# Type one-hot construction moved from the Vector engine to the Scalar engine, one-hot buffers and matmuls narrowed to 86 relation types

A Trainium2 kernel in raw Bass, reviewed for correctness before it was run.

## The reference

~~~python
import numpy as np
import jax
import jax.numpy as jnp
def _softmax(x, axis=-1):
    return jax.nn.softmax(x, axis=axis)
def _gelu(x):
    return jax.nn.gelu(x, approximate=True)
def _silu(x):
    return jax.nn.silu(x)
def _sigmoid(x):
    return jax.nn.sigmoid(x)
def _layernorm(x, axis=-1, eps=1e-05):
    m = jnp.mean(x, axis=axis, keepdims=True)
    v = jnp.var(x, axis=axis, keepdims=True)
    return (x - m) / jnp.sqrt(v + eps)
def _scatter_add(tgt, idx, src, axis=0):
    return tgt.at[idx].add(src)
def _segment_sum(src, seg, n):
    return jax.ops.segment_sum(src, seg, n)
kernel_name = 'mk_gnn_resnorm_d2_gnn_r8_7613c3'
def setup_inputs(seed: int=0):
    np.random.seed(seed)
    _w = jnp.asarray
    def _rec_inputs():
        import jax
        import jax.numpy as jnp
        _gk = jax.random.key(seed)
        x = -0.0009044 + 1 * jax.random.normal(jax.random.fold_in(_gk, 1), (12500, 32), jnp.float32)
        _s = jax.random.randint(jax.random.fold_in(_gk, 2), (100000,), 0, 12500, jnp.int32)
        _d = jax.random.randint(jax.random.fold_in(_gk, 3), (100000,), 0, 12500, jnp.int32)
        _loop = jnp.arange(12500, dtype=jnp.int32)
        src = jnp.concatenate([_s, _d, _loop])
        dst = jnp.concatenate([_d, _s, _loop])
        _o = jnp.argsort(dst, stable=True)
        src = src[_o]
        dst = dst[_o]
        edge_attr_32 = 0.000196303 + 1.00016 * jax.random.normal(jax.random.fold_in(_gk, 12), (212500, 32), jnp.float32)
        edge_type_86 = jax.random.randint(jax.random.fold_in(_gk, 14), (212500,), 0, 86, jnp.int32)
        return (x, src, dst, edge_attr_32, edge_type_86)
    x, src, dst, edge_attr_32, edge_type_86 = _rec_inputs()
    def _L0_gnn_setup():
        import jax, jax.numpy as jnp
        import numpy as np
        N_NODES = 6250
        N_EDGES = 100000
        X_DIM = 32
        E_DIM = 32
        HID = 64
        OUT = 32
        key = jax.random.key(seed)
        ks = jax.random.split(key, 6)
        x = jax.random.normal(ks[0], (N_NODES, X_DIM), dtype=jnp.float32)
        edge_index = jax.random.randint(ks[1], (2, N_EDGES), 0, N_NODES, dtype=jnp.int64)
        edge_attr = jax.random.normal(ks[2], (N_EDGES, E_DIM), dtype=jnp.float32)
        in_dim = 2 * X_DIM + E_DIM
        W1 = jax.random.normal(ks[3], (in_dim, HID), dtype=jnp.float32) * (1.0 / np.sqrt(in_dim))
        b1 = jnp.zeros((HID,), dtype=jnp.float32)
        W2 = jax.random.normal(ks[4], (HID, OUT), dtype=jnp.float32) * (1.0 / np.sqrt(HID))
        b2 = jnp.zeros((OUT,), dtype=jnp.float32)
        return {'x': x, 'edge_index': edge_index, 'edge_attr': edge_attr, 'W1': W1, 'b1': b1, 'W2': W2, 'b2': b2}
    _L0_gnn_all = _L0_gnn_setup()
    _L0_gnn_in = {k: v for k, v in _L0_gnn_all.items() if k in ('W1', 'b1', 'W2', 'b2')}
    del _L0_gnn_all
    def _L1_gnn_setup():
        import jax, jax.numpy as jnp
        import numpy as np
        N_NODES = 6250
        N_EDGES = 100000
        INP_DIM = 32
        OUT_DIM = 32
        ATTN_DIM = 32
        NUM_RELS = 86
        NUM_BASES = 16
        GAMMA = 0.0
        key = jax.random.key(seed)
        ks = jax.random.split(key, 12)
        return {'h': jax.random.normal(ks[0], (N_NODES, INP_DIM), jnp.float32), 'weight': jax.random.normal(ks[1], (NUM_BASES, INP_DIM, OUT_DIM), jnp.float32), 'w_comp': jax.random.normal(ks[2], (NUM_RELS, NUM_BASES), jnp.float32), 'self_loop_weight': jax.random.normal(ks[3], (INP_DIM, OUT_DIM), jnp.float32), 'A1_w': jax.random.normal(ks[4], (ATTN_DIM, INP_DIM), jnp.float32), 'A1_b': jax.random.normal(ks[5], (ATTN_DIM,), jnp.float32), 'A2_w': jax.random.normal(ks[6], (ATTN_DIM, INP_DIM), jnp.float32), 'A2_b': jax.random.normal(ks[7], (ATTN_DIM,), jnp.float32), 'rel_emb': jax.random.normal(ks[8], (NUM_RELS, ATTN_DIM), jnp.float32), 'src': jax.random.randint(ks[9], (N_EDGES,), 0, N_NODES, jnp.int32), 'dst': jax.random.randint(ks[10], (N_EDGES,), 0, N_NODES, jnp.int32), 'etype': jax.random.randint(ks[11], (N_EDGES,), 0, NUM_RELS, jnp.int32)}
    _L1_gnn_all = _L1_gnn_setup()
    _L1_gnn_in = {k: v for k, v in _L1_gnn_all.items() if k in ('weight', 'w_comp', 'self_loop_weight', 'A1_w', 'A1_b', 'A2_w', 'A2_b', 'rel_emb')}
    del _L1_gnn_all
    return {'x': x, 'src': src, 'dst': dst, 'edge_attr_32': edge_attr_32, 'edge_type_86': edge_type_86, 'L0_gnn_W1': _L0_gnn_in['W1'], 'L0_gnn_b1': _L0_gnn_in['b1'], 'L0_gnn_W2': _L0_gnn_in['W2'], 'L0_gnn_b2': _L0_gnn_in['b2'], 'L1_gnn_weight': _L1_gnn_in['weight'], 'L1_gnn_w_comp': _L1_gnn_in['w_comp'], 'L1_gnn_self_loop_weight': _L1_gnn_in['self_loop_weight'], 'L1_gnn_A1_w': _L1_gnn_in['A1_w'], 'L1_gnn_A1_b': _L1_gnn_in['A1_b'], 'L1_gnn_A2_w': _L1_gnn_in['A2_w'], 'L1_gnn_A2_b': _L1_gnn_in['A2_b'], 'L1_gnn_rel_emb': _L1_gnn_in['rel_emb']}
def reference(x, src, dst, edge_attr_32, edge_type_86, L0_gnn_W1, L0_gnn_b1, L0_gnn_W2, L0_gnn_b2, L1_gnn_weight, L1_gnn_w_comp, L1_gnn_self_loop_weight, L1_gnn_A1_w, L1_gnn_A1_b, L1_gnn_A2_w, L1_gnn_A2_b, L1_gnn_rel_emb):
    import jax
    import jax.numpy as jnp
    def _L0_gnn_ref(x, edge_index, edge_attr, W1, b1, W2, b2):
        import jax, jax.numpy as jnp
        import numpy as np
        N_NODES = 6250
        N_EDGES = 100000
        X_DIM = 32
        E_DIM = 32
        HID = 64
        OUT = 32
        num_nodes = x.shape[0]
        rol, col = (edge_index[0], edge_index[1])
        e_feat = jnp.concatenate([x[rol], x[col], edge_attr], axis=-1)
        h = jax.nn.relu(e_feat @ W1 + b1)
        v = h @ W2 + b2
        x_cand = jax.ops.segment_max(v, col, num_segments=num_nodes)
        return jnp.maximum(x_cand, x[:, -v.shape[-1]:])
    def _L1_gnn_ref(h, weight, w_comp, self_loop_weight, A1_w, A1_b, A2_w, A2_b, rel_emb, src, dst, etype):
        import jax, jax.numpy as jnp
        import numpy as np
        N_NODES = 6250
        N_EDGES = 100000
        INP_DIM = 32
        OUT_DIM = 32
        ATTN_DIM = 32
        NUM_RELS = 86
        NUM_BASES = 16
        GAMMA = 0.0
        E = src.shape[0]
        N = h.shape[0]
        x = h[src]
        y = h[dst]
        c = w_comp[etype]
        xb = jnp.einsum('ei,bio->ebo', x, weight)
        msg = jnp.einsum('eb,ebo->eo', c, xb)
        x_hat = x @ A1_w.T + A1_b
        y_hat = y @ A2_w.T + A2_b + rel_emb[etype]
        scale = jnp.sqrt(jnp.asarray(INP_DIM, h.dtype))
        a = jnp.tanh(jax.nn.relu(jnp.sum(x_hat * y_hat, axis=-1) / scale))
        a = jnp.where(a > GAMMA, a, jnp.zeros_like(a))
        nei = jax.ops.segment_sum(a[:, None] * msg, dst, num_segments=N)
        last_e = jax.ops.segment_max(jnp.arange(E, dtype=jnp.int32), dst, num_segments=N)
        last_e = jnp.clip(last_e, 0, E - 1)
        curr = h[src[last_e]] @ self_loop_weight
        in_deg = jax.ops.segment_sum(jnp.ones((E,), h.dtype), dst, num_segments=N)
        h_new = jnp.where((in_deg > 0)[:, None], nei + curr, jnp.zeros_like(nei))
        return jax.nn.relu(h_new)
    edge_index = jnp.stack([src, dst])
    x = _layernorm(x + _L0_gnn_ref(x, edge_index, edge_attr_32, L0_gnn_W1, L0_gnn_b1, L0_gnn_W2, L0_gnn_b2), axis=-1)
    x = _layernorm(x + _L1_gnn_ref(x, L1_gnn_weight, L1_gnn_w_comp, L1_gnn_self_loop_weight, L1_gnn_A1_w, L1_gnn_A1_b, L1_gnn_A2_w, L1_gnn_A2_b, L1_gnn_rel_emb, src, dst, edge_type_86), axis=-1)
    return x
_drawn_inputs = setup_inputs
def setup_inputs(seed=0):
    import zlib
    import numpy as np
    out = dict(_drawn_inputs(seed))
    spreads = {'L0_gnn_b1': (0.0, 0.1), 'L0_gnn_b2': (0.0, 0.1)}
    factors = {}
    for name, (base, spread) in spreads.items():
        noise = np.random.default_rng([zlib.crc32(name.encode()), seed]).standard_normal(out[name].shape)
        drawn = base * np.exp(spread * noise) if base else spread * noise
        out[name] = jnp.asarray(drawn.astype(out[name].dtype))
    for name, factor in factors.items():
        out[name] = (out[name] * factor).astype(out[name].dtype)
    return out
~~~

## The kernel before

This version passed the check below.

Parts that the change does not touch are left out, as marked.

~~~python
from contextlib import ExitStack
import numpy as np
import concourse.bass as bass
from concourse import mybir
P = 128
N_NODES, N_EDGES = 12500, 212500
F = 32
HID = 64
BASES = 16
STREAMS = 4
LEN = 512
TILES = LEN // P
SLOTS = STREAMS * TILES
STEPS = -(-N_EDGES // (STREAMS * LEN))
STEPS += -STEPS % 8
STREAM = STEPS * LEN
EDGES = STREAMS * STREAM
ROW = EDGES // P
NODE_COLS = -(-N_NODES // P)
NODES = P * NODE_COLS
CHUNK = 14
CHUNKS = NODE_COLS // CHUNK
GROUPS = [(a, min(a + 4, CHUNK)) for a in range(0, CHUNK, 4)]
SHIFT = 16384
SEARCH = 11
SEARCHES = (NODE_COLS + 1) // SEARCH
EARLY_COLS = 5 * SEARCH - 1
COUNTS_ALONE = 8
HALVES = [(0, 1024), (1024, ROW)]
PARTS = 3
KCH = BASES // 4
BIG = 3.0e38
EPS = 1e-5
PRE = 8
AHEAD = 4
HOT = 3
HOTS = (2, 3, 3, 3)
EARLY1 = 2
EARLY_TILES = EARLY1 * SLOTS - 4
FIRST_HOT1 = 6
LAST_HOT1 = STEPS - 2
FEW_HOT = STEPS - 5
PIECES = {1: (2, 4), 2: (5, 8), 3: (7, 12)}
HOTS1 = (1,)
PIECES1 = {1: (0, 0, 6, 11, 11, 16, 21)}
PICK = 14
CLASSES = NODES // (PICK * P)
HOT_COLS = STEPS * HOT
CLASS_COLS = HOT_COLS + EARLY_TILES
C_BANK = [(2, 3, 6)[n % 3] for n in range(SLOTS - 1)] + [3]
C_FREE = [max(m for m in range(-SLOTS, n) if C_BANK[m % SLOTS] == C_BANK[n]) + 1 for n in range(SLOTS)]
G_BUFS = 8
IN_FLIGHT = 3
BURST = 4
STEP_WORK = 26
PICK_WORK = PARTS * CLASSES
SLACK0 = 120
SLACK1 = 3
ZERO = 2 * ROW
N_ZERO = EDGES * F // (P * ZERO)
LATE = 2 * STREAMS * LEN + G_BUFS * LEN + 2 * STREAMS * LEN
LATE = max(LATE, ZERO + 3 * ROW + ROW + 1 + (NODE_COLS + 1) * P // 2)
fp32, fp16, bf16, i32 = mybir.dt.float32, mybir.dt.float16, mybir.dt.bfloat16, mybir.dt.int32
ALU = mybir.AluOpType
ACT = mybir.ActivationFunctionType
AX = mybir.AxisListType
# ... lines 67 to 112 left out
def build(nc, t):
    ctx = ExitStack()
    with ctx:
        def sb(name, shape, dt=fp32):
            return ctx.enter_context(nc.sbuf_tensor(name, shape, dt))
        def dram(name, shape, dt=fp32):
            return nc.dram_tensor(name, shape, dt, kind="Internal").ap()
        def sem(name):
            return ctx.enter_context(nc.semaphore(name))
        keep_dram = dram("keep_dram", [EDGES], bf16)
        type_dram = dram("type_dram", [EDGES], bf16)
        spread = dram("spread", [EDGES + NODES, F])
        max_rows = dram("max_rows", [EDGES, F])
        sum_rows = dram("sum_rows", [EDGES, 2 * F])
        h_dram = dram("h_dram", [NODES, F])
        xs_dram = [dram(f"xs_dram{u}", [P, LEN]) for u in range(2)]
        y_dram = dram("y_dram", [NODES, F])
        class_dram = dram("class_dram", [STEPS * HOT * P], fp16)
        early_dram = dram("early_dram", [EARLY_TILES * P], fp16)
        onehot_dram = dram("onehot_dram", [STEPS * P, STREAMS * LEN], bf16)
        hot_dram = dram("hot_dram", [STEPS * P, max(HOTS1) * CLASSES * P], bf16)
        ident = sb("ident", [P, P])
        w1 = sb("w1", [P, 3, P])
        w2 = sb("w2", [P, 2, HID])
        b1 = sb("b1", [P, 1])
        b2 = sb("b2", [P, F])
        a1w = sb("a1w", [P, P])
        a1b = sb("a1b", [P, 1])
        a2w = sb("a2w", [P, P])
        a2b = sb("a2b", [P, F])
        self_w = sb("self_w", [P, P])
        basis = sb("basis", [P, KCH, F])
        ones_blk = sb("ones_blk", [P, P])
        sel = sb("sel", [P, 2 * KCH, P], bf16)
        rel = sb("rel", [P, F + BASES])
        rest = sb("rest", [P, F + BASES])
        rest2 = sb("rest2", [P, F + BASES])
        rel_parts = sb("rel_parts", [P, PARTS, F + BASES], bf16)
        comp_lhs = sb("comp_lhs", [P, 64], bf16)
        row_id = sb("row_id", [P, 1])
        node_half = sb("node_half", [P, NODE_COLS + 1])
        spare_id = sb("spare_id", [P, NODE_COLS])
# ... lines 155 to 162 left out
        type_i = early[:, 2 * ROW:3 * ROW].bitcast(i32)
        keep_b = early[:, 3 * ROW:3 * ROW + ROW // 2].bitcast(bf16)
        type_b = early[:, 3 * ROW + ROW // 2:4 * ROW].bitcast(bf16)
        sel_f = early[:, 4 * ROW:4 * ROW + 2 * KCH * P].rearrange("p (k n) -> p k n", n=P)
        head = sb("head", [P, 1], i32)
# ... lines 168 to 202 left out
        xg1 = rows_in[:, 0:2 * SLOTS * F].rearrange("p (u k f) -> p u k f", u=2, f=F)
        xs = rows_in[:, 2 * SLOTS * F:2 * SLOTS * F + 2 * LEN].rearrange("p (u n) -> p u n", u=2)
        hot1_room = rows_in[:, 2 * SLOTS * F + 2 * LEN:].bitcast(bf16)
        def hot1(s):
            n = hot1_count(s.at)
            start = s.slot(2) * max(HOTS1) * CLASSES * P
            return hot1_room[:, start:start + n * CLASSES * P].rearrange("p (c t n) -> p c t n", c=CLASSES, t=n)
        ea = sb("ea", [P, 2, LEN])
        sp_in = sb("sp_in", [P, 2, SLOTS, F])
        keep = sb("keep", [P, 4, LEN], bf16)
        fresh = sb("fresh", [P, 2, LEN], bf16)
        xt = sb("xt", [P, 2, LEN])
        dt_ = sb("dt_", [P, 2, LEN])
        hid = sb("hid", [P, 2, 2, LEN])
        scan = sb("scan", [P, 2, LEN])
        hot_f, div_f = (hid[:, :, :, :].rearrange("p u q n -> p (u q n)")[:, 2 * CLASS_COLS * k:2 * CLASS_COLS * (k + 1)]
                        for k in range(2))
        over, hot_i, div_i = (tile[:, :, :].rearrange("p u n -> p (u n)")[:, 0:2 * CLASS_COLS]
                              for tile in (xt, scan, dt_))
        hot_i, div_i = hot_i.bitcast(i32), div_i.bitcast(i32)
        class_no = over.bitcast(fp16)[:, 0:CLASS_COLS]
        out0 = sb("out0", [P, 2, SLOTS, F])
        late = sb("late", [P, LATE])
        at = [0]
        def part(n):
            at[0] += n
            return late[:, at[0] - n:at[0]]
        x4 = part(2 * STREAMS * LEN).rearrange("p (u g n) -> p u g n", u=2, g=STREAMS)
        prod = part(G_BUFS * LEN).rearrange("p (b n) -> p b n", b=G_BUFS)
        types = part(STREAMS * LEN).bitcast(bf16).rearrange("p (u g n) -> p u g n", u=2, g=STREAMS)
        onehot = part(STREAMS * LEN).bitcast(bf16).rearrange("p (u g n) -> p u g n", u=2, g=STREAMS)
        out1_all = early[:, 3 * NODE_COLS * F - 4 * SLOTS * 2 * F:].rearrange("p (u k f) -> p u k f", u=4, k=SLOTS)
        out1 = [out1_all[:, (u + 1) % 4] for u in range(4)]
        at[0] = 0
        zero = part(ZERO)
        lift = part(ROW)
        lift_parts = part(ROW + 1).bitcast(bf16).rearrange("p (c n) -> p c n", c=2)
        below = part((NODE_COLS + 1) * P // 2).bitcast(bf16).rearrange("p (t n) -> p t n", n=P)
        counted = part(ROW).bitcast(bf16).rearrange("p (u n) -> p u n", u=2)
        block_i = part(ROW).bitcast(i32)
        at[0] = 0
        class_in = part(HOT * P).bitcast(fp16).rearrange("p (u t n) -> p u t n", u=2, t=HOT)
        picks = part(2 * PICK * F).rearrange("p (u f h) -> p u f h", u=2, h=PICK)
        half_hot = CLASSES * HOT * P // 2
        class_hot = [room[:, 0:half_hot].bitcast(bf16).rearrange("p (c t n) -> p c t n", t=HOT, c=CLASSES)
                     for room in (block_i.bitcast(fp32), lift)]
        x_parts = early[:, 0:PARTS * NODE_COLS * F // 2].bitcast(bf16).rearrange(
            "p (c q n) -> p c q n", c=CLASSES, q=PARTS)
        x_rest = node_b[:, :, :].rearrange("p t f -> p (t f)"), node_c[:, :, :].rearrange("p t f -> p (t f)")
        at[0] = 2 * STREAMS * LEN
        h_rest = part(2 * PICK * F).rearrange("p (k n) -> p k n", k=2)
        early_in = part(TILES * P).bitcast(fp16).rearrange("p (u j n) -> p u j n", u=2, j=TILES)
        early_hot = part(CLASSES * P).bitcast(bf16).rearrange("p (u c n) -> p u c n", u=2, c=CLASSES)
        early_picks = part(2 * PICK * F).rearrange("p (u f h) -> p u f h", u=2, h=PICK)
        at[0] = (2 * STREAMS + G_BUFS + 2 * STREAMS) * LEN
        h_low = part(NODE_COLS * F // 2).bitcast(bf16).rearrange("p (c n) -> p c n", c=CLASSES)
        picks1 = part(max(HOTS1) * PICK * F).rearrange("p (t f h) -> p t f h", f=F, h=PICK)
# ... lines 260 to 264 left out
        def lanes_last(tile):
            return tile.rearrange("p (f k) -> p k f", f=F)
        comp = sb("comp", [P, 2, 2, LEN], bf16)
        query, score = (hid[:, 0, k, :] for k in range(2))
        weight = xt
        node_t = hid[:, 1, 1, :]
        psum = ctx.enter_context(nc.psum_tensor("psum", [P, 8, 512], fp32))
# ... lines 272 to 274 left out
        hot_bank = [bank[6 + u][:, 0:PICK * F] for u in range(2)]
        hot_bank1 = [bank[5][:, 0:PICK * F]]
        def hot1_bank(s, t):
            return hot_bank1[t - hot1_count(s.at)]
        lane_v = lane[:, 0:HOT_COLS].rearrange("p (s t) -> p s t", t=HOT)
        early_bank = [bank[2 + u][:, 0:PICK * F] for u in range(2)]
        loaded = sem("loaded")
        heads_in = sem("heads_in")
        search_in = sem("search_in")
        edges_in = sem("edges_in")
        filled = sem("filled")
        zeroed = sem("zeroed")
        parted = sem("parted")
        prepared = sem("prepared")
        prep_out = sem("prep_out")
        lifted = sem("lifted")
        below_ready = sem("below_ready")
        fetched = [sem(f"fetched{u}") for u in range(2)]
        dve_counted = sem("dve_counted")
        act_counted = sem("act_counted")
        rows_read = sem("rows_read")
        placed = sem("placed")
        x_spread = sem("x_spread")
        ends_in = sem("ends_in")
        ends_out = sem("ends_out")
        dve_done = sem("dve_done")
        rows_got = [sem(f"rows_got{c}") for c in range(CHUNKS)]
        border_in = [sem(f"border_in{n}") for n in range(2)]
        centred = sem("centred")
        squared = sem("squared")
        var_ready = sem("var_ready")
        dev_ready = sem("dev_ready")
        node_ready = sem("node_ready")
        turned = sem("turned")
        turned_sb = sem("turned_sb")
        mapped = sem("mapped")
        y_ready = sem("y_ready")
        picked = sem("picked")
        added = sem("added")
        h_out = sem("h_out")
        y_out = sem("y_out")
        y_spread = sem("y_spread")
        result_out = sem("result_out")
        idx_in = [[sem(f"idx_in{n}_{u}") for u in range((PRE, 2)[n])] for n in range(2)]
        ea_in = [sem(f"ea_in{u}") for u in range(2)]
        types_in = [sem(f"types_in{u}") for u in range(2)]
        spread_in = [[sem(f"spread_in{n}_{u}") for u in range(2)] for n in range(2)]
        keep_in = [[sem(f"keep_in{n}_{u}") for u in range(4)] for n in range(2)]
        gathered = [[sem(f"gathered{n}_{u}") for u in range((PRE, 2)[n])] for n in range(2)]
        stored = [[sem(f"stored{n}_{u}") for u in range((2, 4)[n])] for n in range(2)]
        x_turned = [sem(f"x_turned{n}") for n in range(2)]
        x_ready = [sem(f"x_ready{n}") for n in range(2)]
        s_turned = [sem(f"s_turned{n}") for n in range(2)]
        d_ready = [sem(f"d_ready{n}") for n in range(2)]
        scanned = [sem(f"scanned{n}") for n in range(2)]
        o_turned = [sem(f"o_turned{n}") for n in range(2)]
        o_ready = [sem(f"o_ready{n}") for n in range(2)]
        fresh_ready = sem("fresh_ready")
        hid_done = sem("hid_done")
        relu_done = sem("relu_done")
        v_done = sem("v_done")
        onehot_ready = sem("onehot_ready")
        onehot_out = [sem(f"onehot_out{u}") for u in range(2)]
        onehot_in = [sem(f"onehot_in{u}") for u in range(2)]
        comp_done = sem("comp_done")
# ... lines 340 to 376 left out
        N_CONST = 16
        N_SEARCH = 8
# ... lines 379 to 403 left out
        def wait_step(eng, s, semaphore, each=1, lag=0, more=0):
            wait_count(eng, s, semaphore, (s.at - lag + 1) * each + more)
        found = [psum[:, 4 * u:4 * u + 4, :].rearrange("p b n -> p (b n)")[:, 0:ROW] for u in range(2)]
        rows_found = [psum[:, 4 * u + 3, 256:256 + NODE_COLS + 1] for u in range(2)]
        spread_v = spread[0:EDGES, :].rearrange("(s p k) f -> s p k f", s=STEPS, p=P)
        spread_heads = spread[0:STREAMS, :]
        max_v = max_rows.rearrange("(s p k) f -> s p k f", s=STEPS, p=P)
        sum_v = sum_rows.rearrange("(s p k) f -> s p k f", s=STEPS, p=P)
        keep_v = keep_dram.rearrange("(g s n) -> s g n", g=STREAMS, s=STEPS)
        type_v = type_dram.rearrange("(g s n) -> s g n", g=STREAMS, s=STEPS)
        ea_v = t["edge_t"].rearrange("p (s n) -> s p n", s=STEPS)
        idx_v = t["src_t"]
        class_v = class_dram.rearrange("(s n) -> s n", s=STEPS)
        hot_v = hot_dram.rearrange("(s p) n -> s p n", p=P)
        onehot_v = onehot_dram.rearrange("(s p) n -> s p n", p=P)
        h_nodes = h_dram.rearrange("(p t) f -> p t f", p=P)
        y_nodes = y_dram.rearrange("(p t) f -> p t f", p=P)
        full = N_NODES // NODE_COLS
        tail = N_NODES - full * NODE_COLS
        out_full = t["out"][0:full * NODE_COLS, :].rearrange("(p t) f -> p t f", p=full)
        out_tail = t["out"][full * NODE_COLS:, :].rearrange("(p t) f -> p t f", p=1)
        def border_rows(eng, table, n):
            ends = table[EDGES - STREAMS:EDGES, 0:F]
            eng.dma_start(border[:, :, :], ends.partition_broadcast(P)).then_inc(border_in[n], 16)
        @block.sync
        def _(sp):
            def index_load0(s):
                if not s.known or s.at >= PRE:
                    wait_count(sp, s, gathered[0][s.slot(PRE)], gathered0(s, 0))
# ... lines 433 to 447 left out
            sp.dma_start(type_i, t["type_rows"]).then_inc(edges_in, 16)
            for tile, name in ((row_id, "row_id"),
                               (ident, "ident"), (w1, "w1"), (w2, "w2"), (b1, "b1"), (a1w, "a1w"),
                               (a1b, "a1b"), (a2w, "a2w"), (self_w, "self_w"), (basis, "basis"),
                               (ones_blk, "ones_blk"), (sel_f, "sel"), (x, "x_nodes")):
                every = tuple(slice(None) for _ in tile.shape)
                sp.dma_start(tile[every], t[name]).then_inc(loaded, 16)
            sp.dma_start(b2[:, :], t["b2"].partition_broadcast(P)).then_inc(loaded, 16)
            sp.dma_start(a2b[:, :], t["a2b"].partition_broadcast(P)).then_inc(loaded, 16)
            sp.dma_start(rel[:, :], t["rel"]).then_inc(loaded, 16)
            sp.wait_ge(filled, 1)
            flat = spread[0:EDGES, :].rearrange("e f -> (e f)").rearrange("(k p n) -> k p n", p=P, n=ZERO)
            for k in range(N_ZERO):
                sp.dma_start(flat[k], zero).then_inc(zeroed, 16)
            sp.wait_ge(prepared, 2)
            sp.dma_start(keep_dram.rearrange("(p n) -> p n", p=P), keep_b).then_inc(prep_out, 16)
            sp.dma_start(type_dram.rearrange("(p n) -> p n", p=P), type_b).then_inc(prep_out, 16)
            sp.wait_ge(prep_out, 32)
            def class_load(s):
                wait_step(sp, s, hot_built, lag=2)
                sp.dma_start(class_in[:, s.slot(2)].rearrange("p t n -> p (t n)"),
                             class_v[s.at].partition_broadcast(P)).then_inc(classes_in[s.slot(2)], 16)
            def hot_save(s):
                wait_step(sp, s, hot_built)
                n = max(HOTS1)
                sp.dma_start(hot_v[s.at][:, 0:n * CLASSES * P].rearrange("p (c t n) -> p c t n", c=CLASSES, t=n),
                             class_hot[s.slot(2)][:, :, HOT - n:HOT, :]).then_inc(hot_saved[s.slot(2)], 16)
            def hot_load(s):
                wait_count(sp, s, hot1_done, hot1_before(s.at - 1))
                sp.dma_start(hot1(s).rearrange("p c t n -> p (c t n)"),
                             hot_v[s.at][:, 0:hot1_count(s.at) * CLASSES * P]).then_inc(hot1_in[s.slot(2)], 16)
            def types_load(s):
                wait_step(sp, s, onehot_ready, lag=2)
                sp.dma_start(types[:, s.slot(2)], type_v[s.at].partition_broadcast(P)).then_inc(types_in[s.slot(2)], 16)
            def onehot_save(s):
                wait_step(sp, s, onehot_ready)
                sp.dma_start(onehot_v[s.at].rearrange("p (g n) -> p g n", g=STREAMS), onehot[:, s.slot(2)]
                             ).then_inc(onehot_out[s.slot(2)], 16)
            def onehot_load(s):
                wait_step(sp, s, comp_done, lag=2)
                wait_step(sp, s, rel_done, lag=2)
                sp.dma_start(onehot[:, s.slot(2)], onehot_v[s.at].rearrange("p (g n) -> p g n", g=STREAMS)
                             ).then_inc(onehot_in[s.slot(2)], 16)
            def keep_load(n, s):
                wait_step(sp, s, scanned[n], lag=4)
                for g in range(STREAMS):
                    sp.dma_start(keep[F * g:F * g + F, s.slot(4), :],
                                 keep_v[s.at][g].partition_broadcast(F)).then_inc(keep_in[n][s.slot(4)], 16)
            sp.wait_ge(zeroed, 16 * N_ZERO)
            sp.wait_ge(class_ready, 1)
            sp.dma_start(class_dram.rearrange("(p n) -> p n", p=P), class_no[:, 0:HOT_COLS]).then_inc(class_out, 16)
            sp.dma_start(early_dram.rearrange("(p n) -> p n", p=P), class_no[:, HOT_COLS:CLASS_COLS]
                         ).then_inc(class_out, 16)
            sp.wait_ge(class_out, 32)
            class_load(Step(PRE, 0, 0))
            class_load(Step(PRE, 0, 1))
# ... lines 504 to 537 left out
            def early_load(q):
                sp.dma_start(early_in[:, q % 2].rearrange("p j n -> p (j n)"), early_v[q].partition_broadcast(P)
                             ).then_inc(early_loaded[q % 2], 16)
            early_load(0)
            early_load(1)
            for n in range(EARLY1):
                sp.wait_ge(onehot_out[n], 16 * (STEPS // 2))
            for n in range(EARLY1):
                onehot_load(Step(4, 0, n))
# ... lines 547 to 598 left out
        def _(pool):
# ... lines 600 to 604 left out
            def gather(out, table, index, done):
                paced()
                pool.indirect_dma_start(out=out, out_offset=None, in_=table,
                                        in_offset=bass.IndirectOffsetOnAxis(ap=index, axis=0),
                                        engine_sem=pool_issued).then_inc(done, 16)
            def scatter(table, index, rows_, done):
                paced()
                pool.indirect_dma_start(out=table, out_offset=bass.IndirectOffsetOnAxis(ap=index, axis=0),
                                        in_=rows_, in_offset=None, engine_sem=pool_issued).then_inc(done, 16)
            def after_search(call, first_call, first_col):
                col = first_col + (call - first_call) * 9 // 10
# ... lines 616 to 699 left out
        @block.scalar
        def _(act):
            act.wait_ge(search_in, 16 * N_SEARCH)
            for k in range(1, NODE_COLS + 1, 2):
                for q, (a, b) in enumerate(HALVES):
                    act.wait_ge(fetched[1], 2 * (k // 2) + q + 1)
                    if k > 1:
                        act.wait_ge(act_counted, 2 * (k // 2) + q - 1)
                    act.activation(counted[:, 1, a:b], found[1][:, a:b], ACT.Sign, bias=node_half[:, k:k + 1],
                                   scale=-1.0, accum_out=inside[:, q, k:k + 1]).then_inc(act_counted, 1)
            act.wait_ge(loaded, 16 * N_CONST)
            def store(n, s, tile, view):
                wait_step(act, s, o_ready[n])
                act.dma_start(view[s.at], tile).then_inc(stored[n][s.slot(len(stored[n]))], 16)
            def step0(s):
                u = s.slot(2)
                wait_step(act, s, x_turned[0])
                wait_step(act, s, hid_done, each=2, lag=2)
                act.copy(xt[:, u, :], bank[0][:, :]).then_inc(x_ready[0], 1)
                for q in range(2):
                    wait_step(act, s, hid_done, each=2, more=q - 1)
                    wait_step(act, s, v_done, lag=2)
                    act.activation(hid[:, u, q, :], bank[2 + q][:, :], ACT.Relu,
                                   bias=b1[:, 0:1]).then_inc(relu_done, 1)
                wait_step(act, s, o_turned[0])
                wait_out(act, s, stored[0])
                act.copy(out0[:, u].rearrange("p k f -> p (k f)"), bank[5][:, :]).then_inc(o_ready[0], 1)
                store(0, s, out0[:, u], max_v)
            each_step(step0, PRE)
            def layer_norm(n):
                act.wait_ge(centred, n + 1)
                act.activation(node_c[:, :, :], node_b[:, :, :], ACT.Square).then_inc(squared, 1)
                act.wait_ge(var_ready, n + 1)
                act.activation(stat_b[:, :], stat_a[:, :], ACT.Sqrt, bias=eps[:, 0:1],
                               scale=1.0 / F).then_inc(dev_ready, 1)
            def turned_copy(n):
                act.wait_ge(turned, n + 1)
                if n > 0:
                    act.wait_ge(mapped, n)
                whole = P * sum(b - a == 4 for a, b in GROUPS)
                rest_rows = F * (CHUNK % 4)
                act.copy(node_t[:, 0:whole], bank[6][:, 0:whole])
                act.copy(node_t[0:rest_rows, whole:whole + P],
# ... lines 743 to 758 left out
            def attend(s):
                wait_step(act, s, sum_done)
                act.activation(weight[:, s.slot(2), :], bank[1][:, :], ACT.Tanh, scale=float(F) ** -0.5
                               ).then_inc(weight_ready, 1)
            def src_copy(s):
# ... lines 764 to 800 left out
        def _(dve):
# ... lines 802 to 807 left out
            link(dve.memset(eps[:, :], EPS))
            link(dve.memset(comp_lhs[:, :], 0.0))
            dve.wait_ge(search_in, 16 * N_SEARCH)
            link(dve.tensor_tensor(lift, dst_i, block_i, ALU.subtract))
# ... lines 812 to 815 left out
            link(dve.tensor_copy(head_f[:, :], head[:, :]))
            link(dve.tensor_scalar(head_col[:, :], minus_col[:, :], head_f[:, 0:1], None, ALU.add))
            def count(k):
                for q, (a, b) in enumerate(HALVES):
                    dve.wait_ge(fetched[0], 2 * (k // 2) + q + 1)
                    if k > 0:
                        dve.wait_ge(dve_counted, 2 * (k // 2) + q - 1)
                    dve.tensor_scalar(counted[:, 0, a:b], found[0][:, a:b], node_less[:, k:k + 1], None,
                                      ALU.is_lt, ALU.add, accum_out=inside[:, q, k:k + 1]
                                      ).then_inc(dve_counted, 1)
            def table_row(edge, out, a, b):
                link(dve.tensor_scalar(out, edge, float(STREAMS), None, ALU.mult))
                for g in range(1, STREAMS):
                    link(dve.tensor_scalar(past[:, a:b], edge, float(g * STREAM), float(1 - EDGES), ALU.is_ge,
# ... lines 830 to 877 left out
            def build_hot(s, a=0, b=CLASSES):
# ... lines 879 to 884 left out
                for c in range(a, b):
                    last_ = dve.tensor_scalar(class_hot[u][:, c, tiles, :], class_in[:, u, tiles, :],
                                              class_id[:, c:c + 1], None, ALU.is_equal)
                if b == CLASSES:
                    last_.then_inc(hot_built, 1)
            def find_lanes(s):
                size = [P, hot_tiles(s), PICK]
                lanes = lane_v[:, s.at, HOT - hot_tiles(s):HOT]
                dve.tensor_tensor(lane_hot[:, 0:hot_tiles(s), :], bc(lane_id[:, :], size, 1), bc(lanes, size, 2),
                                  ALU.is_equal).then_inc(lane_ready, 1)
            def pick_tile(s, t):
                size = [P, F, PICK]
# ... lines 897 to 915 left out
            for c in range(SEARCHES):
# ... lines 917 to 919 left out
                if c == 1:
                    dve.wait_ge(edges_in, 32)
                    dve.tensor_tensor(keep_b, dst_i, prev_i, ALU.is_equal).then_inc(prepared, 1)
                    dve.tensor_copy(type_b, type_i).then_inc(prepared, 1)
                if c == 2:
                    find_classes()
# ... lines 926 to 947 left out
            for g in range(1, STREAMS):
                link(dve.tensor_scalar(crosses2[:, g, :], begin, float(g * STREAM), None, ALU.is_lt))
                link(dve.tensor_scalar(crosses[:, g, :], last[:, :], float(g * STREAM), None, ALU.is_ge))
                link(dve.tensor_tensor(crosses[:, g, :], crosses[:, g, :], crosses2[:, g, :], ALU.mult))
                link(dve.tensor_scalar(no_cross[:, g, :], crosses[:, g, :], -1.0, BIG, ALU.add, ALU.mult))
            dve.wait_ge(loaded, 16 * N_CONST)
            link(dve.tensor_copy(rel_parts[:, 0, :], rel[:, :]))
            link(dve.tensor_tensor(rest[:, :], rel[:, :], rel_parts[:, 0, :], ALU.subtract))
            link(dve.tensor_copy(rel_parts[:, 1, :], rest[:, :]))
            link(dve.tensor_tensor(rest2[:, :], rest[:, :], rel_parts[:, 1, :], ALU.subtract))
            link(dve.tensor_copy(rel_parts[:, 2, :], rest2[:, :]))
            for q in range(PARTS):
                link(dve.tensor_copy(comp_lhs[:, q * BASES:(q + 1) * BASES], rel_parts[:, q, F:F + BASES]))
            dve.tensor_copy(sel[:, :, :], sel_f[:, :, :]).then_inc(parted, 1)
            for n in range(2, PRE):
                step = Step(PRE, 0, n)
                find_lanes(step)
                for t in range(hot_tiles(step)):
                    pick_tile(step, t)
                if n + 2 < PRE:
                    build_hot(step.plus(2))
            def before(s, tile, start=0.0):
                u = s.slot(2)
                return start if s.known and s.at == 0 else tile[:, 1 - u, LEN - 1:LEN]
            def spread_scan(n, s, b):
                wait_in(dve, s, keep_in[n], 16 * STREAMS)
                wait_step(dve, s, s_turned[n])
                if n == 0:
                    wait_step(dve, s, d_ready[0], lag=1)
                dve.tensor_tensor_scan(dt_[:, s.slot(2), :], keep[:, s.slot(4), :], bank[b][:, :],
                                       before(s, dt_), ALU.mult, ALU.add).then_inc(d_ready[n], 1)
            def one_hot(s):
                wait_in(dve, s, types_in)
                wait_out(dve, s, onehot_out)
                dve.tensor_scalar(onehot[:, s.slot(2), :, :], types[:, s.slot(2), :, :], row_id[:, 0:1], None,
                                  ALU.is_equal).then_inc(onehot_ready, 1)
            def step0(s):
                u = s.slot(2)
                wait_step(dve, s, hid_done, each=2, lag=2)
                spread_scan(0, s, 1)
                wait_step(dve, s, scanned[0], lag=2)
                dve.tensor_scalar(fresh[:, u, :], keep[:, s.slot(4), :], -1.0, BIG, ALU.add, ALU.mult
                                  ).then_inc(fresh_ready, 1)
                if hot(s.plus(3)):
                    build_hot(s.plus(3))
                n = s.plus(2)
                if pe_picks(n):
                    find_lanes(n)
                    pick_tile(n, 0)
                wait_step(dve, s, v_done)
                wait_step(dve, s, fresh_ready)
                wait_step(dve, s, o_turned[0], lag=2)
                wait_step(dve, s, scanned[0], lag=1)
                dve.tensor_tensor_scan(scan[:, u, :], fresh[:, u, :], bank[4][:, :], before(s, scan, -BIG),
                                       ALU.add, ALU.max).then_inc(scanned[0], 1)
                if pe_picks(n):
                    for t in range(1, hot_tiles(n)):
                        pick_tile(n, t)
                one_hot(s)
            each_step(step0, PRE)
            shape = [P, CHUNK, F]
            def layer_norm(n, out):
                link(dve.tensor_reduce(stat_a[:, :], node_a[:, :, :], AX.X, ALU.add))
                link(dve.tensor_scalar(stat_c[:, :], stat_a[:, :], 1.0 / F, None, ALU.mult))
                dve.tensor_tensor(node_b[:, :, :], node_a[:, :, :], bc(stat_c[:, :], shape, 2), ALU.subtract
                                  ).then_inc(centred, 1)
                dve.wait_ge(centred, n + 1)
                dve.wait_ge(squared, n + 1)
                dve.tensor_reduce(stat_a[:, :], node_c[:, :, :], AX.X, ALU.add).then_inc(var_ready, 1)
                dve.wait_ge(dev_ready, n + 1)
                link(dve.reciprocal(stat_c[:, :], stat_b[:, :]))
                dve.tensor_tensor(out, node_b[:, :, :], bc(stat_c[:, :], shape, 2), ALU.mult
                                  ).then_inc(node_ready, 1)
                dve.wait_ge(node_ready, n + 1)
            first_step = Step(4, 0, 0)
            def build_early(n):
# ... lines 1024 to 1027 left out
                for c in range(CLASSES):
                    last_ = dve.tensor_scalar(early_hot[:, u, c, :], early_in[:, q % 2, n % TILES, :],
                                              class_id[:, c:c + 1], None, ALU.is_equal)
                last_.then_inc(early_built, 1)
            build_early(0)
# ... lines 1033 to 1084 left out
            def find_lane(s):
                n = hot1_count(s.at)
                size = [P, n, PICK]
                dve.tensor_tensor(lane_hot[:, 0:n, :], bc(lane_id[:, :], size, 1),
                                  bc(lane_v[:, s.at, HOT - n:HOT], size, 2), ALU.is_equal).then_inc(lane1_ready, 1)
            def mask_hot(s, t):
                size = [P, F, PICK]
# ... lines 1092 to 1127 left out
            def pick_early(n):
                u, size = n % 2, [P, F, PICK]
                link(dve.tensor_tensor(lane_hot[:, u:u + 1, :], bc(lane_id[:, :], [P, 1, PICK], 1),
                                       bc(lane[:, HOT_COLS + n:HOT_COLS + n + 1], [P, 1, PICK], 2), ALU.is_equal))
                dve.wait_ge(early_done, n + 1)
                if n >= 2:
# ... lines 1134 to 1168 left out
        def _(pe):
# ... lines 1170 to 1203 left out
            def pick_products(s, a, b):
                for n in range(a, b):
# ... lines 1206 to 1210 left out
                    if c == 0:
                        wait_count(pe, s, hot_read, tile_count(s, t) - 1)
                    for q in range(PARTS):
                        last_ = pe.matmul(hot_bank[tile_slot(s, t)],
                                          class_hot[s.slot(2)][:, c, HOT - hot_tiles(s) + t, :], x_parts[:, c, q, :],
                                          start=c == 0 and q == 0, stop=c == CLASSES - 1 and q == PARTS - 1)
                    if c == CLASSES - 1:
                        last_.then_inc(hot_done, 1)
# ... lines 1219 to 1293 left out
                for g in range(STREAMS):
                    last_ = pe.matmul(bank[7][F * g:F * g + F, :], basis[:, k, :],
                                      prod[:, (k * STREAMS + g) % G_BUFS, :], start=k == 0, stop=k == KCH - 1,
                                      tile_position=(0, F * g))
                last_.then_inc(msg_done, 1)
            def score_sum(s):
                wait_step(pe, s, score_ready)
                pe.matmul(bank[1][:, :], ones_blk[:, :], score, start=True, stop=True).then_inc(sum_done, 1)
            def compose(s):
                wait_in(pe, s, onehot_in)
                wait_step(pe, s, score_ready, lag=1)
                wait_step(pe, s, weight_ready, lag=1)
                for g in range(STREAMS):
                    o = 64 * (g % 2)
                    last_ = pe.matmul(bank[g // 2][o:o + 64, :], comp_lhs[:, :], onehot[:, s.slot(2), g, :],
                                      start=True, stop=True, tile_position=(0, o))
                last_.then_inc(comp_done, 1)
            def relate(s):
                wait_in(pe, s, onehot_in)
                wait_step(pe, s, query_ready, lag=1)
                if has_pick(s):
                    wait_count(pe, s, hot1_read, hot1_before(s.at + 1))
                for q in range(PARTS):
                    for g in range(STREAMS):
                        last_ = pe.matmul(bank[5][F * g:F * g + F, :], rel_parts[:, q, 0:F],
                                          onehot[:, s.slot(2), g, :], start=q == 0, stop=q == PARTS - 1,
                                          tile_position=(0, F * g))
                last_.then_inc(rel_done, 1)
            def source_turn(s):
                if picked_early(s):
                    pe.wait_ge(early_ready, SLOTS * s.at + early_tiles(s))
                if not picked_early(s) or s.at == 1:
                    wait_count(pe, s, gathered[1][s.slot(2)], gathered1(s, 1))
                if has_pick(s):
                    wait_count(pe, s, hot1_ready, hot1_before(s.at + 1))
                if picked_early(s):
                    wait_step(pe, s, x_ready[1], lag=1)
                else:
                    wait_step(pe, s, comp_ready, each=2, more=-1)
                out = bank[0][:, :].rearrange("p (n j) -> p j n", j=TILES)
# ... lines 1334 to 1337 left out
            def hot_rows(s, piece):
                each = CLASSES * PARTS
                a, b = PIECES1[hot1_count(s.at)][piece:piece + 2]
                for n in range(a, b):
# ... lines 1342 to 1345 left out
                    if rest == 0:
                        wait_step(pe, s, query_ready, lag=1)
                    c, q = divmod(rest, PARTS)
                    last_ = pe.matmul(hot1_bank(s, t), hot1(s)[:, c, t, :], h_parts[q][:, c, :],
                                      start=rest == 0, stop=rest == each - 1)
# ... lines 1351 to 1413 left out
            def pick_early(n):
# ... lines 1415 to 1418 left out
                if n >= 2:
                    pe.wait_ge(early_read, n - 1)
                for k in range(CLASSES * PARTS):
                    c, q = divmod(k, PARTS)
                    last_ = pe.matmul(early_bank[u], early_hot[:, u, c, :], h_parts[q][:, c, :],
                                      start=k == 0, stop=k == CLASSES * PARTS - 1)
                last_.then_inc(early_done, 1)
            for n in range(SLOTS):
# ... lines 1427 to 1452 left out
def kernel(x, src, dst, edge_attr_32, edge_type_86, L0_gnn_W1, L0_gnn_b1, L0_gnn_W2, L0_gnn_b2,
# ... lines 1454 to 1457 left out
    f32 = np.float32
    xs, src, dst, types, attr = (np.asarray(a) for a in (x, src, dst, edge_type_86, edge_attr_32))
    pad = EDGES - N_EDGES
    x_pad = np.concatenate([xs, np.zeros((NODES - N_NODES, F), f32)])
    src_pad = np.concatenate([src, np.zeros(pad, src.dtype)])
    dst_pad = np.concatenate([dst, np.full(pad, NODES, dst.dtype)])
    type_pad = np.concatenate([types, np.zeros(pad, types.dtype)])
    attr_pad = np.concatenate([attr, np.zeros((pad, F), f32)])
    prev = np.concatenate([np.full(1, -1, dst.dtype), dst_pad[:-1]])
# ... lines 1467 to 1475 left out
    for half in range(2):
        for q in range(PARTS):
            for k in range(KCH):
                for b in range(4):
# ... lines 1480 to 1483 left out
    rel[:n_types, F:] = np.asarray(L1_gnn_w_comp)
    nodes = (np.arange(P)[:, None] * NODE_COLS + np.arange(NODE_COLS + 1)[None, :]).astype(f32)
    arrays = {
        "x_dram": x_pad,
# ... lines 1488 to 1494 left out
        "step_98": np.tile(nodes[:, 0], (P, 1)),
        "minus_col": np.tile(-np.arange(NODE_COLS + 1, dtype=f32), (P, 1)),
        "hot_rows": np.concatenate([src_t[:, :, SLOTS - HOT:].transpose(0, 2, 1).reshape(P, HOT_COLS),
                                    src_t[0:EARLY1].transpose(0, 2, 1).reshape(-1, P)[:EARLY_TILES].reshape(P, EARLY_TILES)], axis=1),
        "hot_cols": np.concatenate([src_t[:, :, SLOTS - HOT:].transpose(1, 0, 2).reshape(P, HOT_COLS),
                                    src_t[0:EARLY1].transpose(1, 0, 2).reshape(P, -1)[:, :EARLY_TILES]], axis=1),
        "class_id": np.arange(CLASSES, dtype=f32)[None, :] + CLASSES * np.arange(P, dtype=f32)[:, None],
        "lane_id": np.tile(np.arange(PICK, dtype=f32), (P, 1)),
        "heads4": dst_pad[::STREAM].reshape(STREAMS, 1),
# ... lines 1504 to 1506 left out
        "b1": np.tile(np.asarray(L0_gnn_b1), 2).reshape(P, 1),
        "b2": np.asarray(L0_gnn_b2),
        "a1w": _blocks(np.asarray(L1_gnn_A1_w).T, 4),
        "a1b": np.tile(np.asarray(L1_gnn_A1_b), 4).reshape(P, 1),
# ... lines 1511 to 1517 left out
        "sel": sel.reshape(P, 2 * KCH, P),
        "row_id": np.arange(P, dtype=f32).reshape(P, 1),
        "node_less": nodes - SHIFT,
        "node_half": nodes - (SHIFT + 0.5),
# ... lines 1522 to 1525 left out
    t = {k: nc.dram_tensor("in_" + k, a.shape, mybir.dt.from_np(a.dtype), kind="ExternalInput").ap()
         for k, a in arrays.items()}
    t["out"] = nc.dram_tensor("out", (N_NODES, F), fp32, kind="ExternalOutput").ap()
# ... lines 1529 to 1532 left out
~~~

## The change

The change takes the building of each step's relation-type one-hot off the Vector engine, which carries the scans and row picks of layer 0, and puts it at the end of the Scalar engine's step. The Scalar engine squares the difference between row number and type into a scratch view `gap`, then forms `Relu(1 - gap)`, which is 1 on a match and 0 elsewhere. Only the 86 partitions that hold a real type are loaded, built, saved, reloaded and contracted over, so less data moves. The semaphore `prep_out` is folded into `prepared` to make room for `type_gap`.

~~~diff
--- before.py
+++ after.py
@@ -6,8 +6,9 @@
 N_NODES, N_EDGES = 12500, 212500
 F = 32
 HID = 64
 BASES = 16
+TYPES = 86
 STREAMS = 4
 LEN = 512
 TILES = LEN // P
 SLOTS = STREAMS * TILES
@@ -128,9 +129,9 @@
         xs_dram = [dram(f"xs_dram{u}", [P, LEN]) for u in range(2)]
         y_dram = dram("y_dram", [NODES, F])
         class_dram = dram("class_dram", [STEPS * HOT * P], fp16)
         early_dram = dram("early_dram", [EARLY_TILES * P], fp16)
-        onehot_dram = dram("onehot_dram", [STEPS * P, STREAMS * LEN], bf16)
+        onehot_dram = dram("onehot_dram", [STEPS * TYPES, STREAMS * LEN], bf16)
         hot_dram = dram("hot_dram", [STEPS * P, max(HOTS1) * CLASSES * P], bf16)
         ident = sb("ident", [P, P])
         w1 = sb("w1", [P, 3, P])
         w2 = sb("w2", [P, 2, HID])
@@ -230,8 +231,9 @@
         x4 = part(2 * STREAMS * LEN).rearrange("p (u g n) -> p u g n", u=2, g=STREAMS)
         prod = part(G_BUFS * LEN).rearrange("p (b n) -> p b n", b=G_BUFS)
         types = part(STREAMS * LEN).bitcast(bf16).rearrange("p (u g n) -> p u g n", u=2, g=STREAMS)
         onehot = part(STREAMS * LEN).bitcast(bf16).rearrange("p (u g n) -> p u g n", u=2, g=STREAMS)
+        gap = late[:, 2 * STREAMS * LEN:3 * STREAMS * LEN].bitcast(bf16).rearrange("p (u g n) -> p u g n", u=2, g=STREAMS)
         out1_all = early[:, 3 * NODE_COLS * F - 4 * SLOTS * 2 * F:].rearrange("p (u k f) -> p u k f", u=4, k=SLOTS)
         out1 = [out1_all[:, (u + 1) % 4] for u in range(4)]
         at[0] = 0
         zero = part(ZERO)
@@ -285,9 +287,8 @@
         filled = sem("filled")
         zeroed = sem("zeroed")
         parted = sem("parted")
         prepared = sem("prepared")
-        prep_out = sem("prep_out")
         lifted = sem("lifted")
         below_ready = sem("below_ready")
         fetched = [sem(f"fetched{u}") for u in range(2)]
         dve_counted = sem("dve_counted")
@@ -316,8 +317,9 @@
         y_spread = sem("y_spread")
         result_out = sem("result_out")
         idx_in = [[sem(f"idx_in{n}_{u}") for u in range((PRE, 2)[n])] for n in range(2)]
         ea_in = [sem(f"ea_in{u}") for u in range(2)]
+        type_gap = sem("type_gap")
         types_in = [sem(f"types_in{u}") for u in range(2)]
         spread_in = [[sem(f"spread_in{n}_{u}") for u in range(2)] for n in range(2)]
         keep_in = [[sem(f"keep_in{n}_{u}") for u in range(4)] for n in range(2)]
         gathered = [[sem(f"gathered{n}_{u}") for u in range((PRE, 2)[n])] for n in range(2)]
@@ -414,9 +416,9 @@
         ea_v = t["edge_t"].rearrange("p (s n) -> s p n", s=STEPS)
         idx_v = t["src_t"]
         class_v = class_dram.rearrange("(s n) -> s n", s=STEPS)
         hot_v = hot_dram.rearrange("(s p) n -> s p n", p=P)
-        onehot_v = onehot_dram.rearrange("(s p) n -> s p n", p=P)
+        onehot_v = onehot_dram.rearrange("(s p) n -> s p n", p=TYPES)
         h_nodes = h_dram.rearrange("(p t) f -> p t f", p=P)
         y_nodes = y_dram.rearrange("(p t) f -> p t f", p=P)
         full = N_NODES // NODE_COLS
         tail = N_NODES - full * NODE_COLS
@@ -459,11 +461,11 @@
             flat = spread[0:EDGES, :].rearrange("e f -> (e f)").rearrange("(k p n) -> k p n", p=P, n=ZERO)
             for k in range(N_ZERO):
                 sp.dma_start(flat[k], zero).then_inc(zeroed, 16)
             sp.wait_ge(prepared, 2)
-            sp.dma_start(keep_dram.rearrange("(p n) -> p n", p=P), keep_b).then_inc(prep_out, 16)
-            sp.dma_start(type_dram.rearrange("(p n) -> p n", p=P), type_b).then_inc(prep_out, 16)
-            sp.wait_ge(prep_out, 32)
+            sp.dma_start(keep_dram.rearrange("(p n) -> p n", p=P), keep_b).then_inc(prepared, 16)
+            sp.dma_start(type_dram.rearrange("(p n) -> p n", p=P), type_b).then_inc(prepared, 16)
+            sp.wait_ge(prepared, 2 + 32)
             def class_load(s):
                 wait_step(sp, s, hot_built, lag=2)
                 sp.dma_start(class_in[:, s.slot(2)].rearrange("p t n -> p (t n)"),
                              class_v[s.at].partition_broadcast(P)).then_inc(classes_in[s.slot(2)], 16)
@@ -477,17 +479,17 @@
                 sp.dma_start(hot1(s).rearrange("p c t n -> p (c t n)"),
                              hot_v[s.at][:, 0:hot1_count(s.at) * CLASSES * P]).then_inc(hot1_in[s.slot(2)], 16)
             def types_load(s):
                 wait_step(sp, s, onehot_ready, lag=2)
-                sp.dma_start(types[:, s.slot(2)], type_v[s.at].partition_broadcast(P)).then_inc(types_in[s.slot(2)], 16)
+                sp.dma_start(types[0:TYPES, s.slot(2)], type_v[s.at].partition_broadcast(TYPES)).then_inc(types_in[s.slot(2)], 16)
             def onehot_save(s):
                 wait_step(sp, s, onehot_ready)
-                sp.dma_start(onehot_v[s.at].rearrange("p (g n) -> p g n", g=STREAMS), onehot[:, s.slot(2)]
+                sp.dma_start(onehot_v[s.at].rearrange("p (g n) -> p g n", g=STREAMS), onehot[0:TYPES, s.slot(2)]
                              ).then_inc(onehot_out[s.slot(2)], 16)
             def onehot_load(s):
                 wait_step(sp, s, comp_done, lag=2)
                 wait_step(sp, s, rel_done, lag=2)
-                sp.dma_start(onehot[:, s.slot(2)], onehot_v[s.at].rearrange("p (g n) -> p g n", g=STREAMS)
+                sp.dma_start(onehot[0:TYPES, s.slot(2)], onehot_v[s.at].rearrange("p (g n) -> p g n", g=STREAMS)
                              ).then_inc(onehot_in[s.slot(2)], 16)
             def keep_load(n, s):
                 wait_step(sp, s, scanned[n], lag=4)
                 for g in range(STREAMS):
@@ -710,8 +712,17 @@
             act.wait_ge(loaded, 16 * N_CONST)
             def store(n, s, tile, view):
                 wait_step(act, s, o_ready[n])
                 act.dma_start(view[s.at], tile).then_inc(stored[n][s.slot(len(stored[n]))], 16)
+            def one_hot(s):
+                u = s.slot(2)
+                wait_in(act, s, types_in)
+                act.activation(gap[0:TYPES, u], types[0:TYPES, u], ACT.Square, bias=row_id[0:TYPES, 0:1],
+                               scale=-1.0).then_inc(type_gap, 1)
+                wait_step(act, s, type_gap)
+                wait_out(act, s, onehot_out)
+                act.activation(onehot[0:TYPES, u], gap[0:TYPES, u], ACT.Relu, bias=1.0, scale=-1.0
+                               ).then_inc(onehot_ready, 1)
             def step0(s):
                 u = s.slot(2)
                 wait_step(act, s, x_turned[0])
                 wait_step(act, s, hid_done, each=2, lag=2)
@@ -724,8 +735,9 @@
                 wait_step(act, s, o_turned[0])
                 wait_out(act, s, stored[0])
                 act.copy(out0[:, u].rearrange("p k f -> p (k f)"), bank[5][:, :]).then_inc(o_ready[0], 1)
                 store(0, s, out0[:, u], max_v)
+                one_hot(s)
             each_step(step0, PRE)
             def layer_norm(n):
                 act.wait_ge(centred, n + 1)
                 act.activation(node_c[:, :, :], node_b[:, :, :], ACT.Square).then_inc(squared, 1)
@@ -975,13 +987,8 @@
                 if n == 0:
                     wait_step(dve, s, d_ready[0], lag=1)
                 dve.tensor_tensor_scan(dt_[:, s.slot(2), :], keep[:, s.slot(4), :], bank[b][:, :],
                                        before(s, dt_), ALU.mult, ALU.add).then_inc(d_ready[n], 1)
-            def one_hot(s):
-                wait_in(dve, s, types_in)
-                wait_out(dve, s, onehot_out)
-                dve.tensor_scalar(onehot[:, s.slot(2), :, :], types[:, s.slot(2), :, :], row_id[:, 0:1], None,
-                                  ALU.is_equal).then_inc(onehot_ready, 1)
             def step0(s):
                 u = s.slot(2)
                 wait_step(dve, s, hid_done, each=2, lag=2)
                 spread_scan(0, s, 1)
@@ -1002,9 +1009,8 @@
                                        ALU.add, ALU.max).then_inc(scanned[0], 1)
                 if pe_picks(n):
                     for t in range(1, hot_tiles(n)):
                         pick_tile(n, t)
-                one_hot(s)
             each_step(step0, PRE)
             shape = [P, CHUNK, F]
             def layer_norm(n, out):
                 link(dve.tensor_reduce(stat_a[:, :], node_a[:, :, :], AX.X, ALU.add))
@@ -1304,9 +1310,9 @@
                 wait_step(pe, s, score_ready, lag=1)
                 wait_step(pe, s, weight_ready, lag=1)
                 for g in range(STREAMS):
                     o = 64 * (g % 2)
-                    last_ = pe.matmul(bank[g // 2][o:o + 64, :], comp_lhs[:, :], onehot[:, s.slot(2), g, :],
+                    last_ = pe.matmul(bank[g // 2][o:o + 64, :], comp_lhs[0:TYPES, :], onehot[0:TYPES, s.slot(2), g, :],
                                       start=True, stop=True, tile_position=(0, o))
                 last_.then_inc(comp_done, 1)
             def relate(s):
                 wait_in(pe, s, onehot_in)
@@ -1314,10 +1320,10 @@
                 if has_pick(s):
                     wait_count(pe, s, hot1_read, hot1_before(s.at + 1))
                 for q in range(PARTS):
                     for g in range(STREAMS):
-                        last_ = pe.matmul(bank[5][F * g:F * g + F, :], rel_parts[:, q, 0:F],
-                                          onehot[:, s.slot(2), g, :], start=q == 0, stop=q == PARTS - 1,
+                        last_ = pe.matmul(bank[5][F * g:F * g + F, :], rel_parts[0:TYPES, q, 0:F],
+                                          onehot[0:TYPES, s.slot(2), g, :], start=q == 0, stop=q == PARTS - 1,
                                           tile_position=(0, F * g))
                 last_.then_inc(rel_done, 1)
             def source_turn(s):
                 if picked_early(s):
~~~

## The check

The check is the build for the chip, then a run in the instruction-level simulator with its race detector on. The run must end, and the outputs must be finite and agree with the reference within bounds. The ways it can end:

A. it passes
B. a data race: two accesses to the same memory (SBUF, PSUM or DRAM) that nothing orders, a PSUM bank conflict among them
C. a semaphore race: a wait that different increments can meet, or an increment or clear that is not ordered with a wait and can change what the wait sees
D. deadlock or hang: instructions wait on each other for ever, whether the build finds the cycle, the simulator stops, or the run times out
E. NaN or inf turns up in an output or on the way
F. wrong values: finite, but they differ from the reference by more than the check allows
G. a read of memory that was never written or still holds another tile's data, or an access out of bounds
H. the build refuses the kernel: no space, an operand or instruction that the hardware rules do not allow, or a check of the builder such as low-precision accumulation
I. the chip stops the program with an error

## The review, before the run

**Where `gap` lies.** This is the riskiest point, because `gap` is a hand-placed view of `late` rather than a `part()`.

- The constants are STEPS = 104, EDGES = 212992, ROW = 1664, ZERO = 3328 and CLASSES = 12544/1792 = 7.
- `gap = late[:, 2 * STREAMS * LEN:3 * STREAMS * LEN]` is words 4096 to 6144. Slot 0 is 4096–5120 and slot 1 is 5120–6144.
- In layer 1 these words belong to `prod`, which is idle during layer 0. `types` (8192–10240) and `onehot` (10240–12288) do not touch `gap`.
- The preparation overlay starts again at 0: `zero` 0–3328, `lift` 3328–4992, `lift_parts` 4992–6657, `below` from 6657.
- `lift` and `lift_parts` are finished as preparation data by then, but `lift` gets a second life: `for room in (block_i.bitcast(fp32), lift)`.
- With `half_hot` = 7·3·128/2 = 1344, `class_hot[1]` is words 3328–4672, and it is live through the layer 0 loop.

So `gap[:, 0]` and `class_hot[1]` share words 4096–4672 on partitions 0–85. Word 4096 is bf16 element 1536 of `class_hot[1]`, and each class takes 384 elements, so classes 4, 5 and 6 are hit for all three tiles.

**Who orders the two.** In an even step s, say 6, DVE runs `build_hot(s.plus(3))` and fills `class_hot[1]` for step 9. ACT ends the same step with `one_hot(s)`, and its Square writes `gap[0:TYPES, 0]`.

- PE reads `class_hot[s.slot(2)][:, c, ...]` for step 9 in its pick products around step 7. The visible wait on that path is `hot_read`, and `hot_built` is the natural producer wait.
- SP's `hot_save` reads the same tile after `wait_step(sp, s, hot_built)`.
- ACT's `one_hot` waits only on `types_in`, `type_gap` and `onehot_out`. None of these counts `hot_done` or `hot_saved`, and no reader of `class_hot` waits on `type_gap`.

After turning step 6's output, PE can go on to the next picks while ACT is still copying `out0` and squaring. The save DMA is equally free. ACT's write against the PE and DMA reads is therefore unordered. Where the Square comes first, the picks use squared differences in place of one-hot values, so the numbers would be wrong too.

**Checked and found safe.**

- `gap` reuse by ACT itself: `one_hot(s+2)` first waits for its types. `types_load` issues those after `wait_step(sp, s, onehot_ready, lag=2)`, so the earlier Relu has finished reading.
- Square to Relu on one engine: `wait_step(act, s, type_gap)` with one increment per step, 104 in all.
- `onehot` reuse: `wait_out(act, s, onehot_out)` guards the overwrite, and the `onehot_ready` count is still one per step.
- `prepared`: two DVE increments, `wait_ge(prepared, 2)`, then two DMAs of 16 and a wait at 34. Only the full set reaches 34. The Trainium skill, "DMA: Bandwidth & Descriptors", advises a dedicated DMA semaphore that starts at 0, so a strict builder could object. Nothing shown makes the arithmetic wrong.
- Shapes: `onehot_dram` has STEPS·86 rows and `onehot_v` uses `p=TYPES`. Load, save and both matmuls take `[0:TYPES]`, so rows 86–127 are never read.
- The contraction over 86 rows loses nothing, since types run 0–85. The column positions in `tile_position` are unchanged.
- Numerics: row minus type is an exact integer. Its square is 0 or at least 1 after bf16 rounding, so the Relu gives exactly 1 or 0.
- `row_id` is covered by `act.wait_ge(loaded, 16 * N_CONST)`.
- Deadlock: ACT now waits for `types_in` at its step end, as DVE did. The own wait of `types_load` is only `onehot_ready` two steps back, and the waits ahead of it on SP are unchanged.

**Least trust:** the `gap` line, which accounts for `prod` but not for `class_hot[1]` inside `lift`.

Chances: A 3%, B 84%, C 2%, D 2%, E 1%, F 4%, G 1%, H 3%, I 0%.

Forecast: B

## The result

The version failed with a data race.

~~~text
RaceCondition: Single-core race (core 0)
WRITE(late) without proper synchronization with prior op READ(late) that updates hot_saved1 to 80, but this WRITE only waited on hot_saved1 >= 64. The prior op is SDMA packets on HWDGE queue of SP (qSPDynamicHW) engines 0,1,2,3,4,5,6,7,8,9,10,11,12,13,14,15 (#145 on engine 0).
Prior Instruction I-255 :  SP DMACopy wait:S[hot_built]>=10 out=[dt.bfloat16@hot_dram_set+1032192:[[128, 896], [1, 1], [1, 128]]] in=[dt.bfloat16@late_set+6912:[[32642, 128], [384, 7], [1, 128]]] queue=qSPDynamicHW mode=Copy oob_is_err=True cce_op=AluOpType.bypass single_packet=False ant_dge_precooked=False  update:S[hot_saved1]+=16
Current Instruction I-19184 : ACT Activation wait:S[types_in0]>=64 out=[dt.bfloat16@late_set+8192:[[32642, 86], [1, 2048]]] in=[dt.bfloat16@late_set+16384:[[32642, 86], [1, 2048]], dt.float32@row_id_set:[[1, 86], [1, 1]], -1, 0] func=ActivationFunctionType.Square  update:S[type_gap]++1
~~~

## The repair

A later version passed the same check. Against the failing version:

~~~diff
--- before.py
+++ after.py
@@ -226,19 +226,19 @@
         late = sb("late", [P, LATE])
         at = [0]
         def part(n):
             at[0] += n
             return late[:, at[0] - n:at[0]]
         x4 = part(2 * STREAMS * LEN).rearrange("p (u g n) -> p u g n", u=2, g=STREAMS)
         prod = part(G_BUFS * LEN).rearrange("p (b n) -> p b n", b=G_BUFS)
         types = part(STREAMS * LEN).bitcast(bf16).rearrange("p (u g n) -> p u g n", u=2, g=STREAMS)
         onehot = part(STREAMS * LEN).bitcast(bf16).rearrange("p (u g n) -> p u g n", u=2, g=STREAMS)
-        gap = late[:, 2 * STREAMS * LEN:3 * STREAMS * LEN].bitcast(bf16).rearrange("p (u g n) -> p u g n", u=2, g=STREAMS)
+        gap = late[:, 3 * STREAMS * LEN:4 * STREAMS * LEN].bitcast(bf16).rearrange("p (u g n) -> p u g n", u=2, g=STREAMS)
         out1_all = early[:, 3 * NODE_COLS * F - 4 * SLOTS * 2 * F:].rearrange("p (u k f) -> p u k f", u=4, k=SLOTS)
         out1 = [out1_all[:, (u + 1) % 4] for u in range(4)]
         at[0] = 0
         zero = part(ZERO)
         lift = part(ROW)
         lift_parts = part(ROW + 1).bitcast(bf16).rearrange("p (c n) -> p c n", c=2)
         below = part((NODE_COLS + 1) * P // 2).bitcast(bf16).rearrange("p (t n) -> p t n", n=P)
         counted = part(ROW).bitcast(bf16).rearrange("p (u n) -> p u n", u=2)
         block_i = part(ROW).bitcast(i32)
~~~

## Why

**The fault.** One line places the Square's scratch view by hand:

`gap = late[:, 2 * STREAMS * LEN:3 * STREAMS * LEN].bitcast(bf16).rearrange("p (u g n) -> p u g n", u=2, g=STREAMS)`

That is words 4096–6144 of `late`. Slot 0 takes words 4096–5120, which are bf16 elements 8192–10240. Counted against the `part()` calls of the main layout, these words belong to `prod`.

A second layout also starts at word 0: `zero` takes 0–3328 and `lift` takes 3328–4992. `lift` is used again in layer 0 as `class_hot[1]`, through `for room in (block_i.bitcast(fp32), lift)`. With `half_hot` = 7·3·128/2 = 1344 it covers words 3328–4672. The two views share words 4096–4672 on partitions 0–85, which is classes 4, 5 and 6.

**How the message comes about.**

- The read starts at `late_set+6912`. `class_hot[1]` starts at element 6656, and tile 2 adds 256.
- Its target offset 1032192 divided by 128·896 is 9, so this is `hot_save` for step 9. The wait `hot_built>=10` agrees.
- Steps 1, 3, 5, 7 and 9 make five saves on slot 1, so `hot_saved1` goes to 80.
- Class `c` of that read starts at 6912 + 384·c. Classes 4 to 6 start at 8448, 8832 and 9216, all inside `gap` slot 0.
- The write waits on `types_in0>=64`. That is the fourth load of slot 0 (steps 0, 2, 4, 6), so it is step 6's Square, at `late_set+8192`.

In step 6 DVE calls `build_hot(s.plus(3))`, which fills the tile for step 9. SP then issues its save. ACT ends step 6 with `one_hot(s)`, whose waits concern only `types_in`, `type_gap` and `onehot_out`.

The 64 that the tool credits to ACT covers the saves up to step 7. ACT has no wait on `hot_saved1` of its own in `one_hot`. It probably inherits the 64 through DVE, whose guard in `build_hot` is among the lines left out. Nothing carries step 9's save to ACT.

**The repair.** The one changed line moves `gap` to `3 * STREAMS * LEN:4 * STREAMS * LEN`, words 6144–8192.

- These are still `prod` words in the main layout, and they end where `types` begins.
- They are disjoint from `class_hot[1]` (3328–4672), `class_hot[0]` (14657–16001), `class_in` (0–384) and `picks` (384–1280).
- The shared bytes are gone, so this is a cure, not a silenced check.

The new place still lies over other views of `late`: `lift_parts` and `below` from preparation, and `early_hot` (5504–6400) and `early_picks` (6400–7296) later. The later version passed with that.

Nothing else of the change was altered. The narrowing to 86 rows, the move of `one_hot` to ACT and the merging of `prep_out` into `prepared` were all kept in the version that passed.

**Not settled.** The tool message names one race. PE's pick matmuls read the same `class_hot[1]` tile, and no wait in ACT's `one_hot` orders its write after them. Whether they would also have been reported, and whether the outputs would have been wrong, was not run.

## On a chip

It could do harm on a chip: the Square can replace classes 4 to 6 of a pick one-hot on partitions 0–85 before the DMA has saved it, or before PE has used it, which would give wrong node rows. This rests on the addresses in the tool message and on the code, with the Trainium skill's page "Trainium Architecture — The Big Picture", which calls unsynchronised concurrent access to the same memory a real hazard because the engines run independently.

## The review in hindsight

The review was right. The deciding step was to lay out in words the preparation overlay that starts again at 0, not only the layout that `gap` was written against, and to follow `lift` into `class_hot[1]`. That gave "`gap[:, 0]` and `class_hot[1]` share words 4096–4672 on partitions 0–85". It then named the pair of steps, 6 for the write and 9 for the tile, and listed the three semaphores that ACT waits on. The tool reported the save DMA; the review put PE's matmuls first and called the save "equally free".

One real flaw remains. It says that `lift` and `lift_parts` "are finished as preparation data by then" and quotes no line that orders it. It also does not mention `h_rest` (4096–4992), `early_in` (4992–5504) and the start of `early_hot` (5504–6400), which lie in the same words after layer 0. None of these overlaps was reported, but the review did not close them.

## What to carry to other kernels

When a new view is cut by hand from a shared buffer, list in absolute words every other view of that buffer, including those reached by a second layout and by an alias such as `for room in (...)`. Being free in one layout says nothing about another that is live in the same phase. When work moves to another engine with a new scratch area, check that engine's waits against every reader and writer of those bytes, DMA saves included, and their waits against its accesses. The ordering that the old engine's own earlier waits gave does not move with the code.
